# A change to a kernel

A Trainium2 kernel in raw Bass. Each change is traced through the code before it is run; then its result is given, and at the end why.

## The inputs

From the reference program:

~~~python
kernel_name = 'mk_gnn_preln_d2_gnn_r64_1d6bbd'
~~~

The reference program's inputs, by name, type and shape:

~~~text
x: float32 [50000, 128]
src: int32 [12500]
dst: int32 [12500]
edge_attr_128: float32 [12500, 128]
L0_gnn_W1: float32 [128, 512]
L0_gnn_b1: float32 [512]
L0_gnn_W2: float32 [512, 128]
L0_gnn_b2: float32 [128]
L0_gnn_gamma: float32 [128]
L0_gnn_beta: float32 [128]
L1_gnn_mw1: float32 [256, 128]
L1_gnn_mb1: float32 [128]
L1_gnn_uw1: float32 [256, 128]
L1_gnn_ub1: float32 [128]
L1_gnn_uw2: float32 [128, 128]
L1_gnn_ub2: float32 [128]
~~~

## The kernel

This version passes the check below. Parts that the changes do not touch are left out, as marked.

~~~python
from contextlib import ExitStack
import concourse.bass as bass
from concourse import mybir
F32 = mybir.dt.float32
I32 = mybir.dt.int32
BF16 = mybir.dt.bfloat16
ALU = mybir.AluOpType
ACT = mybir.ActivationFunctionType
AX_X = mybir.AxisListType.X
P = 128
G = 7
GR = G * P
BODY = 4
EPS = 1e-5
FAR = 1 << 17
MAGIC = 1597463007.0
CHAIN = 16
SRC, DST, DENSE = "src", "dst", "dense"
def plan(n_edge_groups, n_dense_groups):
    first = [SRC, DENSE] * n_edge_groups
    gap = [DENSE] * 4
    second = [DST, DENSE] * n_edge_groups
# ... lines 23 to 28 left out
        lo, hi = start + lag + (BODY if start == 0 else 0), start + len(part) - ahead
# ... lines 30 to 35 left out
    def __init__(self, s, body=None, bodies=1):
        self.s, self.body, self.bodies = s, body, bodies
    def at(self, f, back=0):
        q = self.s - back
        if self.body is None:
            return f(q)
        step = f(q + BODY) - f(q)
        assert f(q + (self.bodies - 1) * BODY) == f(q) + (self.bodies - 1) * step
        return f(q) + (self.body * step if step else 0)
def gnn_program(nc, x, e, src_t, dst_t, prev_t, keys, after, ident, edge_no, w1, b1, w2, b2, gamma, beta,
                mw1, mb1, uw1, ub1, uw2, ub2, out):
    N, D = x.shape
    NT = src_t.shape[1]
    NE = NT * P
    NG = NT // G
    HID = w1.shape[1]
    HC = HID // P
    ND = -(-N // GR)
    assert D == P and NT % G == 0 and NG % 2 == 0
    kinds, loops, src_span = plan(NG, ND)
    NQ = len(kinds)
    MEET = src_span + 1
    TICKS = NQ + 8
    def is_kind(q, *which):
        return 0 <= q < NQ and kinds[q] in which
    def exists(q):
        return 0 <= q < NQ
    def count(q, *which):
        return sum(k in which for k in kinds[:max(q + 1, 0)])
    def number(q):
        return count(q, kinds[q]) - 1
    def x_loads(q):
        return sum(16 for i in range(q % 4, q + 1, 4) if kinds[i] == DENSE)
    def x_gathers(q):
        return 16 * G * ((count(q, SRC, DST) - 1) // 2 + 1)
    def wait_x(eng, t, x_loaded, x_gathered, back=0):
        q = t.s - back
        if kinds[q] == DENSE:
            eng.wait_ge(x_loaded[q % 4], t.at(x_loads, back))
        else:
            eng.wait_ge(x_gathered[(count(q, SRC, DST) - 1) % 2], t.at(x_gathers, back))
    def ring(q, each=16):
        return (number(q) // 2 + 1) * each
    def stores(q, *which):
        return sum(16 for i in range(q % 2, min(q + 1, NQ), 2) if kinds[i] in which)
    def dense_row(q):
        n = number(q)
        return 0 if n == 0 else N - GR * (ND - n)
    def run(eng, step, first, ticks, loops, meets={}):
        s = first
        for lo, hi in [*loops, (ticks, ticks)]:
            for s in range(s, lo):
                if s in meets:
                    meets[s]()
                step(Tick(s))
            if hi > lo:
                with eng.Fori(0, (hi - lo) // BODY) as body:
                    for u in range(BODY):
                        step(Tick(lo + u, body, (hi - lo) // BODY))
            s = hi
    ctx = ExitStack()
    with ctx:
        def sb(name, shape, dt=F32):
            return ctx.enter_context(nc.sbuf_tensor(name, shape, dt))
        def sem(name):
            return ctx.enter_context(nc.semaphore(name))
        def sems(name, n):
            return [sem(f"{name}_{i}") for i in range(n)]
        def tiles(name, n):
            return [sb(f"{name}_{i}", [P, G, D]) for i in range(n)]
        v_d = nc.dram_tensor("v_scratch", (NE + P, D), F32).ap()
        m_d = nc.dram_tensor("msg_scratch", (NE + P, D), F32).ap()
        fix_d = nc.dram_tensor("sum_scratch", (NE, D), F32).ap()
        hs_d = nc.dram_tensor("h1_src_scratch", (NE, D), F32).ap()
        hd_d = nc.dram_tensor("h1_dst_scratch", (NE, D), F32).ap()
        zd_d = nc.dram_tensor("x1_h1_dst_scratch", (NE, D), F32).ap()
        slot_d = nc.dram_tensor("slot_of_node_scratch", (N, 1), I32).ap()
        X = tiles("x_in", 4)
        XB = tiles("x_beta", 4)
        W = tiles("work", 4)
        Z = tiles("x1", 4)
        H1 = tiles("h1", 2)
        ZH = tiles("x1_h1", 2)
        Y = tiles("y", 2)
        HT = tiles("h1T", 2)
        S1 = tiles("silu", 2)
        E = tiles("e_in", 2)
        V = tiles("v", 2)
        VG = [sb(f"v_window_{i}", [P, G + 1, D]) for i in range(2)]
        KR = [sb(f"key_row_{i}", [P, GR], I32) for i in range(2)]
        EQ = sb("equal", [P, G + 1, 2 * P])
        KC = sb("key_col_group", [P, G + 1])
        UT = sb("uT", [P, GR])
        HD = sb("hidden", [P, HC, GR])
        IX = [sb(f"gather_index_{i}", [P, G], I32) for i in range(2)]
        MX = [sb(f"map_index_{i}", [P, G], I32) for i in range(2)]
        MV = [sb(f"map_value_{i}", [P, G], I32) for i in range(2)]
        ST = [sb(f"stats_{i}", [P, 3, G, 6]) for i in range(2)]
        RS = [sb(f"rstd_{i}", [P, 3, G]) for i in range(2)]
        NB = [sb(f"minus_mean_rstd_{i}", [P, 3, G]) for i in range(2)]
        CS = sb("chain", [P, 8, 3, G])
# ... lines 137 to 139 left out
        RB = sb("relu_b1", [P, HC, P])
        CR = sb("c_row", [P, D])
        GM = sb("gamma_row", [P, D])
        BT = sb("beta_row", [P, D])
        MW = sb("MW1", [P, 2, D])
        UW = sb("UW1", [P, 2, D])
        U2 = sb("UW2", [P, D])
        UB = sb("UB1", [P, 1])
        ID = sb("ident", [P, P])
        BR = sb("bias_rows", [3, 3, D])
        BS = sb("bias_rest", [3, 3, 3, D])
        BH = sb("bias_high", [3, 3, 3, D], BF16)
        B3 = sb("bias_parts", [3, 3, 4, D], BF16)
        ONE3 = sb("ones3", [3, P], BF16)
        ONES = sb("ones", [P, P])
        SRCI = sb("src_index", [P, NT], I32)
        DSTI = sb("dst_key", [P, NT + 1], I32)
        PRVI = sb("prev_key", [P, NT], I32)
        ENO = sb("edge_number", [P, NT], I32)
        KCF = sb("key_col", [P, NT + 1])
        PKF = sb("prev_key_f", [P, NT])
        ENF = sb("edge_number_f", [P, NT])
        LEAD = sb("leader", [P, NT])
        DGI = sb("dst_gather_index", [P, NT], I32)
        LIX = sb("leader_index", [P, NT], I32)
        SLOT = sb("slot_of_src", [P, NT], I32)
        BAD = sb("bad", [P, 4])
        FST = sb("first_of_key", [P, NT])
        FM = sb("first_in_chunk", [P, 1])
        AFT = sb("edges_to_the_end", [P, NT])
        ZERO = sb("zeros", [3, 512], BF16)
        SINK = sb("sink", [1, 1])
        BADI = sb("bad_i", [1, 1], I32)
        FARI = sb("far", [80, N // 80], I32)
        PS = [ctx.enter_context(nc.psum_tensor(f"ps{i}", [P, 1024], F32)) for i in range(4)]
        HALVES = ((0, 512), (512, GR))
        def flat(t):
            return t[:].rearrange("p t d -> p (t d)")
        def each(row):
            return row[:].unsqueeze(1).broadcast_to([P, G, D])
        def edge_rows(d, row, n=G):
            return d[bass.ds(row, n * P), :].rearrange("(t p) d -> p t d", p=P)
        def node_rows(d, row):
            return d[bass.ds(row, GR), :].rearrange("(p t) d -> p t d", t=G)
# ... lines 184 to 202 left out
        x_loaded = sems("x_loaded", 4)
        x_gathered = sems("x_gathered", 2)
# ... lines 205 to 217 left out
        window_loaded = sems("window_loaded", 2)
        kc_done = sem("kc_done")
        eq_done = sem("eq_done")
        seg_done = sem("seg_done")
        ut_done = sem("ut_done")
        hid_mm = sem("hid_mm")
        hid_act = sem("hid_act")
        agg_mm = sem("agg_mm")
        t_done = sem("t_done")
        ht_done = sem("ht_done")
        u_done = sem("u_done")
        silu_done = sem("silu_done")
        y_mm = sem("y_mm")
        y_done = sem("y_done")
# ... lines 232 to 264 left out
        def equal_tiles(dve, row):
            for j in range(G + 1):
                lo, hi = max(j - 1, 0) * P, min(j + 1, G) * P
                at = P if j == 0 else 0
                ins = dve.tensor_scalar(EQ[:, j, at:at + hi - lo], row[:, lo:hi], KC[:, j:j + 1], None, ALU.is_equal)
            return ins
        def neighbour_sums(pe, ps, rows):
            for u in range(G):
                own = u * P, (u + 1) * P
                pe.matmul(ps[:, own[0]:own[1]], rows[:, u, :], EQ[:, u, P:2 * P],
                          start=(u * P % 512 == 0), stop=False, skip_group_check=True)
                ins = pe.matmul(ps[:, own[0]:own[1]], rows[:, u + 1, :], EQ[:, u + 1, 0:P],
                                start=False, stop=True, skip_group_check=True)
            return ins
        def bias(pe, ps, which):
            for lo, hi in HALVES:
                pe.matmul(ps[:, lo:hi], ONE3[:], B3[:, which].rearrange("k t d -> k (t d)")[:, 0:hi - lo],
                          start=True, stop=False, skip_group_check=True)
        def take_waits(pool):
            pool.tensor_tensor(SINK[:], ONES[0:1, 0:1], ONES[0:1, 0:1], ALU.mult)
        EDGE_TICKS = NG + 3
        edge_loops = [(4, 4 + (NG - 4) // BODY * BODY)]
        def group(t, back=0):
            return t.at(lambda q: q, back), 0 <= t.s - back < NG
# ... lines 289 to 328 left out
        def messages_pe(pe):
            pe.wait_ge(ht_done, ND)
            pe.wait_ge(hid_act, HC * NG)
            pe.wait_ge(silu_done, ND)
            pe.wait_ge(y_done, ND)
            pe.wait_ge(g_done, NQ)
            def step(t):
                s = t.s
                i, there = group(t)
                if there:
                    k = s % 2
                    pe.wait_ge(over[k], t.at(lambda q: 16 * G * (q // 2 + 1)))
                    pe.wait_ge(ms_in[k], t.at(lambda q: 16 * (q // 2 + 1)))
                    if s >= 1:
                        pe.wait_ge(mh_done, i)
                    for u in range(G):
                        pe.transpose(PS[0][:, u * P:(u + 1) * P], X[k][:, u, :], ID[:])
                    if s >= 1:
                        pe.wait_ge(me_done, i)
                    for u in range(G):
                        ins = pe.transpose(PS[1][:, u * P:(u + 1) * P], E[k][:, u, :], ID[:])
                    ins.then_inc(mt_done, 1)
                i, there = group(t, 1)
                if there:
                    k = (s - 1) % 2
                    if s >= 3:
                        pe.wait_ge(msg_done, i - 1)
                    bias(pe, PS[2 + k], 1)
                    pe.wait_ge(mh_done, i + 1)
                    pe.wait_ge(me_done, i + 1)
                    for u in range(G):
                        own = PS[2 + k][:, u * P:(u + 1) * P]
                        pe.matmul(own, HT[k][:, u, :], MW[:, 0, :], start=False, stop=False, skip_group_check=True)
                        ins = pe.matmul(own, S1[k][:, u, :], MW[:, 1, :], start=False, stop=True, skip_group_check=True)
                    ins.then_inc(mm_done, 1)
            run(pe, step, 0, EDGE_TICKS, edge_loops)
        def messages_act(act):
            act.wait_ge(u_done, ND)
            for k in range(2):
                act.wait_ge(y_stored[k], 16 * (ND // 2))
            def step(t):
                s = t.s
                i, there = group(t)
                if there:
                    act.wait_ge(mt_done, i + 1)
                    if s >= 2:
                        act.wait_ge(mm_done, i - 1)
                    act.copy(flat(HT[s % 2]), PS[0][:, 0:GR]).then_inc(mh_done, 1)
                i, there = group(t, 2)
                if there:
                    act.wait_ge(mm_done, i + 1)
                    if s >= 4:
                        act.wait_ge(msg_stored[s % 2], t.at(lambda q: 16 * (q // 2), 2))
                    act.activation(flat(Y[s % 2]), PS[2 + s % 2][:, 0:GR], ACT.Silu).then_inc(msg_done, 1)
            run(act, step, 0, EDGE_TICKS, edge_loops)
        def messages_vector(dve):
            dve.wait_ge(y_mm, ND)
            def step(t):
                s = t.s
                i, there = group(t)
                if there:
                    dve.wait_ge(mt_done, i + 1)
                    if s >= 2:
                        dve.wait_ge(mm_done, i - 1)
                    dve.tensor_copy(flat(S1[s % 2]), PS[1][:, 0:GR]).then_inc(me_done, 1)
            run(dve, step, 0, EDGE_TICKS, edge_loops)
# ... lines 395 to 440 left out
        def update_act(act):
            def step(t):
                s = t.s
                i, there = group(t)
                if there:
                    k = s % 2
                    act.wait_ge(us_done, i + 1)
                    if s >= 2:
                        act.wait_ge(um_done, i - 1)
                    act.copy(flat(W[k]), PS[0][:, 0:GR]).then_inc(ua_done, 1)
                i, there = group(t, 1)
                if there:
                    k = (s - 1) % 2
                    act.wait_ge(um_done, i + 1)
                    if s >= 3:
                        act.wait_ge(uy_mm, i - 1)
                    act.activation(flat(S1[k]), PS[2][:, 0:GR], ACT.Silu, bias=UB[:, 0:1], scale=1.0).then_inc(usilu_done, 1)
            run(act, step, 0, EDGE_TICKS, edge_loops)
# ... lines 459 to 522 left out
        def flagged(eng):
            return eng.value_load(BADI[0:1, 0:1])
        SETS = 1 + NT
        def leaders_sync(sp):
            sp.wait_ge(flag_ready, 1)
            with sp.If(flagged(sp)):
                with sp.Fori(0, NG) as c:
                    sp.wait_ge(first_done, c * (3 * NT) + 1)
                    sp.dma_start(KR[0][:], keys[bass.ds(c * GR, GR)].partition_broadcast(P)).then_inc(first_in, 16)
                    sp.dma_start(UT[:], after[bass.ds(c * GR, GR)].partition_broadcast(P)).then_inc(first_in, 16)
        def leaders_vector(dve):
            product = flat(EQ)[:, 0:GR]
            with dve.If(flagged(dve)):
                dve.memset(FST[:], 0.0).then_inc(first_done, 1)
                dve.wait_ge(first_done, 1)
                with dve.Fori(0, NG) as c:
                    with dve.Fori(0, NT) as i:
# ... lines 540 to 547 left out
                        dve.wait_ge(first_done, n + 2)
                        dve.tensor_tensor(FST[:, bass.ds(i, 1)], FST[:, bass.ds(i, 1)], FM[:], ALU.max).then_inc(first_done, 1)
                        dve.wait_ge(first_done, n + 3)
                dve.tensor_scalar(AFT[:], ENO[:], -1.0, float(NE), ALU.mult, ALU.add).then_inc(first_ends, 1)
# ... lines 552 to 554 left out
        def sums_sync(sp, layer):
            rows = (v_d, m_d)[layer]
            with sp.If(flagged(sp)):
                with sp.Fori(0, NG) as i:
                    sp.dma_start(KR[0][:], keys[bass.ds(i * GR, GR)].partition_broadcast(P)).then_inc(targets[layer], 16)
                    with sp.Fori(0, NG) as j:
                        sp.wait_ge(targets[layer], i * 32 + 16)
                        sp.wait_ge(sums_mm[layer], i * SETS + j * G + 1)
                        sp.dma_start(VG[0][:, 0:G, :], edge_rows(rows, j * GR)).then_inc(source_in[layer], 16)
                    sp.wait_ge(sums_done[layer], i + 1)
                    sp.dma_start(edge_rows(fix_d, i * GR), V[0][:]).then_inc(targets[layer], 16)
                sp.wait_ge(targets[layer], NG * 32)
                sp.dma_start(rows[0:NE, :], fix_d).then_inc(sums_moved[layer], 16)
                sp.wait_ge(sums_moved[layer], 16)
        def sums_pe(pe, layer):
            with pe.If(flagged(pe)):
                with pe.Fori(0, NG) as i:
                    pe.wait_ge(targets[layer], i * 32 + 16)
                    for lo, hi in HALVES:
                        ins = pe.matmul(PS[1][:, lo:hi], ONE3[:], ZERO[:, 0:hi - lo], start=True, stop=False,
                                        skip_group_check=True)
                    ins.then_inc(sums_mm[layer], 1)
                    with pe.Fori(0, NG) as j:
                        pe.wait_ge(source_in[layer], (i * NG + j + 1) * 16)
                        for v in range(G):
                            pe.wait_ge(sums_equal[layer], i * NT + j * G + v + 1)
                            for u in range(G):
                                ins = pe.matmul(PS[1][:, u * P:(u + 1) * P], HD[:, 0, u * P:(u + 1) * P], VG[0][:, v, :],
                                                start=False, stop=True, skip_group_check=True)
                            ins.then_inc(sums_mm[layer], 1)
                    pe.wait_ge(sums_done[layer], i + 1)
        def sums_vector(dve, layer):
            with dve.If(flagged(dve)):
                with dve.Fori(0, NG) as i:
                    with dve.Fori(0, NG) as j:
                        dve.wait_ge(targets[layer], i * 32 + 16)
                        dve.wait_ge(sums_mm[layer], i * SETS + j * G + 1)
                        dve.tensor_copy(KC[:], KCF[:, bass.ds(j * G, G + 1)]).then_inc(sums_key[layer], 1)
                        dve.wait_ge(sums_key[layer], i * (NG + 1) + j + 1)
                        for v in range(G):
                            dve.wait_ge(sums_mm[layer], i * SETS + j * G + v + 1)
                            dve.tensor_scalar(HD[:, 0, :], KR[0][:], KC[:, v:v + 1], None,
                                              ALU.is_equal).then_inc(sums_equal[layer], 1)
                    dve.wait_ge(sums_mm[layer], (i + 1) * SETS)
                    dve.wait_ge(sums_equal[layer], (i + 1) * NT)
                    dve.tensor_copy(KC[:, 0:G], LEAD[:, bass.ds(i * G, G)]).then_inc(sums_key[layer], 1)
                    dve.wait_ge(sums_key[layer], (i + 1) * (NG + 1))
                    for u in range(G):
                        ins = dve.tensor_scalar(V[0][:, u, :], PS[1][:, u * P:(u + 1) * P], KC[:, u:u + 1], None, ALU.mult)
                    ins.then_inc(sums_done[layer], 1)
                dve.wait_ge(sums_done[layer], NG)
        def setup_vector(dve):
            done = [0]
            def then(ins):
                done[0] += 1
                ins.then_inc(prep, 1)
                dve.wait_ge(prep, done[0])
# ... lines 612 to 645 left out
            then(dve.tensor_scalar(tmp3, LEAD[:], -float(FAR), float(FAR), ALU.mult, ALU.add))
            dve.tensor_tensor(LIX[:], tmp3, KCF[:, 0:NT], ALU.add).then_inc(ready, 1)
        SETUP_STEPS = 13
        block = ctx.enter_context(nc.Block())
        CONSTS = [(W1[:], w1), (W2[:], w2.rearrange("(c p) d -> p c d", p=P)),
# ... lines 651 to 656 left out
        TABLES = [(DSTI[:], dst_t), (PRVI[:], prev_t), (SRCI[:], src_t), (ENO[:], edge_no)]
        @block.sync
        def _(sp):
# ... lines 660 to 667 left out
            def step(t):
                s = t.s
                if is_kind(s + 3, DENSE):
                    if s >= 1:
                        sp.wait_ge(h_done, t.at(lambda q: q + 1, 1))
                        sp.wait_ge(x_beta, t.at(lambda q: q + 1, 1))
                    sp.dma_start(X[(s + 3) % 4][:], node_rows(x, t.at(dense_row, -3))).then_inc(x_loaded[(s + 3) % 4], 16)
                if is_kind(s + 3, SRC):
                    n = number(s + 3)
# ... lines 677 to 679 left out
                if is_kind(s + 3, DST):
                    n = number(s + 3)
                    if n >= 2:
                        sp.wait_ge(seg_done, t.at(lambda q: number(q) - 1, -3))
                    row = t.at(lambda q: number(q) * GR, -3)
                    sp.dma_start(VG[n % 2][:], edge_rows(v_d, row, G + 1)).then_inc(window_loaded[n % 2], 16)
                    sp.dma_start(KR[n % 2][:], keys[bass.ds(row, GR)].partition_broadcast(P)).then_inc(window_loaded[n % 2], 16)
                if is_kind(s - 2, SRC):
                    n = number(s - 2)
                    sp.wait_ge(v_done, t.at(lambda q: number(q) + 1, 2))
                    sp.dma_start(edge_rows(v_d, t.at(lambda q: number(q) * GR, 2)), V[n % 2][:]).then_inc(v_stored[n % 2], 16)
                if is_kind(s - 5, SRC, DST):
                    sp.wait_ge(h1_done, t.at(lambda q: q + 1, 5))
                    to = hs_d if kinds[s - 5] == SRC else hd_d
                    sp.dma_start(edge_rows(to, t.at(lambda q: number(q) * GR, 5)), H1[(s - 5) % 2][:]).then_inc(h1_stored[(s - 5) % 2], 16)
                if is_kind(s - 6, DST):
                    n = number(s - 6)
                    sp.wait_ge(zh_done, t.at(lambda q: number(q) + 1, 6))
                    sp.dma_start(edge_rows(zd_d, t.at(lambda q: number(q) * GR, 6)), ZH[n % 2][:]).then_inc(zh_stored[n % 2], 16)
                if is_kind(s - 8, DENSE):
                    n = number(s - 8)
                    sp.wait_ge(y_done, t.at(lambda q: number(q) + 1, 8))
                    if n == 1:
                        sp.wait_ge(y_stored[0], 16)
                    sp.dma_start(node_rows(out, t.at(dense_row, 8)), Y[n % 2][:]).then_inc(y_stored[n % 2], 16)
            def meet():
                for n in range(2):
                    sp.wait_ge(v_stored[n], 16 * (NG // 2))
                sp.wait_ge(slots_cleared, 48)
                sums_sync(sp, 0)
            run(sp, step, -3, TICKS + 1, loops, {0: lambda: leaders_sync(sp), MEET: meet})
            for n in range(2):
                sp.wait_ge(y_stored[n], 16 * (ND // 2))
            sp.wait_ge(h1_stored[0], stores(NQ, SRC, DST))
            for n in range(2):
                sp.wait_ge(zh_stored[n], 16 * (NG // 2))
            messages_sync(sp)
            sp.wait_ge(seg_done, NG)
            sp.wait_ge(eq_done, NG)
            sums_sync(sp, 1)
            update_sync(sp)
        @block.gpsimd
        def _(pool):
# ... lines 723 to 732 left out
            def step(t):
                s = t.s
                if exists(s - 1):
                    wait_x(pool, t, x_loaded, x_gathered, 1)
                    if s >= 5:
                        pool.wait_ge(z_done, t.at(lambda q: q - 3, 1))
# ... lines 739 to 742 left out
                if is_kind(s + 3, SRC, DST):
                    n = count(s + 3, SRC, DST) - 1
                    index = SRCI if kinds[s + 3] == SRC else DGI
                    pool.tensor_copy(IX[n % 2][:], index[:, bass.ds(t.at(lambda q: number(q) * G, -3), G)]).then_inc(index_done, 1)
                    if s >= 1:
                        pool.wait_ge(h_done, t.at(lambda q: q + 1, 1))
                        pool.wait_ge(x_beta, t.at(lambda q: q + 1, 1))
                    pool.wait_ge(index_done, t.at(lambda q: count(q, SRC, DST), -3))
                    take_waits(pool)
                    for u in range(G):
                        pool.indirect_dma_start(
                            out=X[(s + 3) % 4][:, u, :], out_offset=None, in_=x,
                            in_offset=bass.IndirectOffsetOnAxis(ap=IX[n % 2][:, u:u + 1], axis=0),
                            bounds_check=last_node, oob_is_err=False).then_inc(x_gathered[n % 2], 16)
                if is_kind(s - 5, DST):
                    n = number(s - 5)
                    pool.wait_ge(h1_done, t.at(lambda q: q + 1, 5))
                    if n >= 2:
                        pool.wait_ge(zh_stored[n % 2], t.at(lambda q: ring(q) - 16, 5))
                    pool.tensor_tensor(ZH[n % 2][:], Z[(s - 5) % 4][:], H1[(s - 5) % 2][:], ALU.add).then_inc(zh_done, 1)
                if is_kind(s, SRC):
                    n = number(s)
                    if s == 0:
                        pool.wait_ge(slots_cleared, 48)
                    if n >= 2:
                        pool.wait_ge(slots_set[n % 2], t.at(lambda q: ring(q, 16 * G) - 16 * G))
                    pool.tensor_copy(MX[n % 2][:], LIX[:, bass.ds(t.at(lambda q: number(q) * G), G)]).then_inc(map_index_done, 1)
                    pool.tensor_copy(MV[n % 2][:], ENO[:, bass.ds(t.at(lambda q: number(q) * G), G)]).then_inc(map_index_done, 1)
                    pool.wait_ge(map_index_done, t.at(lambda q: 2 * count(q, SRC)))
                    take_waits(pool)
                    for u in range(G):
                        pool.indirect_dma_start(
                            out=slot_d, out_offset=bass.IndirectOffsetOnAxis(ap=MX[n % 2][:, u:u + 1], axis=0),
                            in_=MV[n % 2][:, u:u + 1], in_offset=None,
                            bounds_check=last_node, oob_is_err=False).then_inc(slots_set[n % 2], 16)
                if is_kind(s, DST):
                    n = number(s)
                    if n == 0:
                        for k in range(2):
                            pool.wait_ge(slots_set[k], 16 * G * (NG // 2))
                    pool.tensor_copy(MX[n % 2][:], SRCI[:, bass.ds(t.at(lambda q: number(q) * G), G)]).then_inc(map_index_done, 1)
                    if n >= 2:
                        pool.wait_ge(slot_kept, t.at(lambda q: number(q) - 1))
                    pool.wait_ge(map_index_done, t.at(lambda q: 2 * NG + count(q, DST)))
                    take_waits(pool)
                    for u in range(G):
                        pool.indirect_dma_start(
                            out=MV[n % 2][:, u:u + 1], out_offset=None, in_=slot_d,
                            in_offset=bass.IndirectOffsetOnAxis(ap=MX[n % 2][:, u:u + 1], axis=0),
                            bounds_check=last_node, oob_is_err=False).then_inc(slots_got[n % 2], 16)
                if is_kind(s - 1, DST):
                    n = number(s - 1)
                    pool.wait_ge(slots_got[n % 2], t.at(lambda q: ring(q, 16 * G), 1))
                    pool.tensor_copy(SLOT[:, bass.ds(t.at(lambda q: number(q) * G, 1), G)], MV[n % 2][:]).then_inc(slot_kept, 1)
            run(pool, step, -3, TICKS, loops)
            messages_pool(pool, last_edge)
            update_pool(pool, last_node)
        @block.scalar
        def _(act):
            act.wait_ge(ready, 1)
            def step(t):
# ... lines 804 to 814 left out
                if exists(s - 2):
# ... lines 816 to 819 left out
                    ins.then_inc(n_done, 1)
                def hidden(c, back):
                    act.wait_ge(hid_mm, t.at(lambda q: number(q) * HC + c + 1, back))
                    if number(s - back) >= 1:
                        act.wait_ge(agg_mm, t.at(lambda q: (number(q) - 1) * HC + c + 1, back))
                    act.activation(HD[:, c, :], PS[1][:, 0:GR], ACT.Relu, bias=B1[:, c:c + 1], scale=1.0).then_inc(hid_act, 1)
                if is_kind(s, DST):
                    hidden(2, 0)
                if is_kind(s - 5, DENSE):
                    n = number(s - 5)
                    act.wait_ge(u_done, t.at(lambda q: number(q) + 1, 5))
                    if n >= 2:
                        act.wait_ge(y_mm, t.at(lambda q: number(q) - 1, 5))
                    act.activation(flat(S1[n % 2]), PS[0][:, 0:GR], ACT.Silu, bias=UB[:, 0:1], scale=1.0).then_inc(silu_done, 1)
                if is_kind(s + 1, DST):
                    act.wait_ge(seg_done, t.at(lambda q: number(q) + 1, -1))
                    if number(s + 1) >= 1:
                        act.wait_ge(hid_mm, t.at(lambda q: number(q) * HC, -1))
                    act.copy(UT[:], PS[1][:, 0:GR]).then_inc(ut_done, 1)
                    hidden(0, -1)
                    hidden(1, -1)
                if is_kind(s, DST):
                    hidden(3, 0)
                if exists(s - 4):
                    q = s - 4
                    act.wait_ge(z_done, t.at(lambda q: q + 1, 4))
                    if is_kind(q - 2, DST):
                        act.wait_ge(zh_done, t.at(lambda q: number(q) + 1, 6))
                    if is_kind(q - 2, DENSE):
                        act.wait_ge(y_mm, t.at(lambda q: number(q) + 1, 6))
                    if is_kind(q - 2, SRC, DST):
                        act.wait_ge(h1_stored[q % 2], t.at(lambda q: stores(q, SRC, DST), 6))
                    for u in range(G):
                        ins = act.activation(H1[q % 2][:, u, :], Z[q % 4][:, u, :], ACT.Relu,
                                             bias=nb[:, 2, u:u + 1], scale=rs[:, 2, u:u + 1])
                    ins.then_inc(h1_done, 1)
            run(act, step, -1, TICKS, loops)
            messages_act(act)
            update_act(act)
        @block.tensor
        def _(pe):
            pe.wait_ge(prep, SETUP_STEPS)
            pe.matmul(PS[1][:, 0:1], ONES[:], BAD[:, 0:1], start=True, stop=True)
# ... lines 863 to 867 left out
            def step(t):
                s = t.s
                def hidden(c, back):
                    if c == 0:
                        pe.wait_ge(ut_done, t.at(lambda q: number(q) + 1, back))
                    else:
                        pe.wait_ge(hid_act, t.at(lambda q: number(q) * HC + c, back))
                    for lo, hi in HALVES:
                        ins = pe.matmul(PS[1][:, lo:hi], W1[:, c * P:(c + 1) * P], UT[:, lo:hi], start=True, stop=True)
                    ins.then_inc(hid_mm, 1)
                def aggregate(c, back):
                    if c == 0:
                        if number(s - back) >= 1:
                            pe.wait_ge(g_done, t.at(lambda q: q - 1, back))
                        bias(pe, PS[3], 0)
                    pe.wait_ge(hid_act, t.at(lambda q: number(q) * HC + c + 1, back))
                    for u in range(G):
                        ins = pe.matmul(PS[3][:, u * P:(u + 1) * P], HD[:, c, u * P:(u + 1) * P], W2[:, c, :],
                                        start=False, stop=(c == HC - 1), skip_group_check=True)
                    ins.then_inc(agg_mm, 1)
                dense = is_kind(s - 5, DENSE)
                if is_kind(s - 1, DST):
                    aggregate(2, 1)
                    aggregate(3, 1)
                if dense:
                    pe.wait_ge(h1_done, t.at(lambda q: q + 1, 5))
                    if number(s - 5) >= 1:
                        pe.wait_ge(silu_done, t.at(lambda q: number(q), 5))
                    for u in range(G):
                        ins = pe.transpose(PS[0][:, u * P:(u + 1) * P], H1[(s - 5) % 2][:, u, :], ID[:])
                    ins.then_inc(t_done, 1)
                if is_kind(s, DST):
                    hidden(2, 0)
                if dense:
                    pe.wait_ge(ht_done, t.at(lambda q: number(q) + 1, 5))
                    for lo, hi in HALVES:
                        ins = pe.matmul(PS[0][:, lo:hi], UW[:, 0, :], flat(HT[number(s - 5) % 2])[:, lo:hi], start=True, stop=True)
                    ins.then_inc(u_done, 1)
                if is_kind(s, DST):
                    hidden(3, 0)
                if dense:
                    n = number(s - 5)
                    if n >= 1:
                        pe.wait_ge(y_done, t.at(lambda q: number(q), 5))
                    bias(pe, PS[2], 2)
                    for rows in (Z[(s - 5) % 4], H1[(s - 5) % 2]):
                        for lo, hi in HALVES:
                            pe.matmul(PS[2][:, lo:hi], ID[:], flat(rows)[:, lo:hi], start=False, stop=False,
                                      skip_group_check=True)
                    pe.wait_ge(silu_done, t.at(lambda q: number(q) + 1, 5))
                    for u in range(G):
                        ins = pe.matmul(PS[2][:, u * P:(u + 1) * P], S1[n % 2][:, u, :], U2[:],
                                        start=False, stop=True, skip_group_check=True)
                    ins.then_inc(y_mm, 1)
                if is_kind(s, DST):
                    aggregate(0, 0)
                    aggregate(1, 0)
                if is_kind(s + 1, DST):
                    n = number(s + 1)
                    pe.wait_ge(window_loaded[n % 2], t.at(lambda q: ring(q, 32), -1))
                    pe.wait_ge(eq_done, t.at(lambda q: number(q) + 1, -1))
                    if n >= 1:
                        pe.wait_ge(hid_act, t.at(lambda q: number(q) * HC, -1))
                    neighbour_sums(pe, PS[1], VG[n % 2]).then_inc(seg_done, 1)
                    hidden(0, -1)
                    hidden(1, -1)
            run(pe, step, -1, TICKS, loops, {MEET: lambda: sums_pe(pe, 0)})
            messages_pe(pe)
            for sem_, n in ((me_done, NG), (msg_done, NG)):
                pe.wait_ge(sem_, n)
            sums_pe(pe, 1)
            update_pe(pe)
        @block.vector
        def _(dve):
            setup_vector(dve)
            def chain(t, k):
                s = t.s
                if not 0 <= s - 1 < NQ + 4:
                    return
                st, rs, nb = ST[(s - 1) % 2], RS[(s - 1) % 2], NB[(s - 1) % 2]
                total, diff, m2, sq, var, r, a, b = (CS[:, i] for i in range(8))
                need = {0: 0, 1: 0, 2: 0, 3: 2, 4: 4, 5: 5}.get(k, k)
                if need:
                    dve.wait_ge(chain_done, t.at(lambda q: CHAIN * q + need, 1))
                if k == 0:
                    if s >= 2:
                        dve.wait_ge(chain_done, t.at(lambda q: CHAIN * q, 1))
                    dve.wait_ge(st_done, t.at(lambda q: q + 1, 1))
                    if s >= 3:
                        last = 7 if exists(s - 7) else 5 if exists(s - 5) else 3
                        dve.wait_ge({7: h1_done, 5: n_done, 3: h_done}[last], t.at(lambda q: q + 1, last))
                if k == 0:
                    ins = dve.tensor_tensor(total, st[:, :, :, 1], st[:, :, :, 4], ALU.add)
                elif k == 1:
                    ins = dve.tensor_tensor(diff, st[:, :, :, 1], st[:, :, :, 4], ALU.subtract)
                elif k == 2:
                    ins = dve.scalar_tensor_tensor(out=m2, in0=st[:, :, :, 2], scalar=EPS * D, in1=st[:, :, :, 5],
                                                   op0=ALU.add, op1=ALU.add)
                elif k == 3:
                    ins = dve.scalar_tensor_tensor(out=sq, in0=diff, scalar=0.25, in1=diff, op0=ALU.mult, op1=ALU.mult)
                elif k == 4:
                    ins = dve.scalar_tensor_tensor(out=var, in0=m2, scalar=1.0 / D, in1=sq, op0=ALU.mult, op1=ALU.add)
                elif k == 5:
                    ins = dve.tensor_scalar(r.bitcast(I32), var.bitcast(I32), -0.5, MAGIC, ALU.mult, ALU.add)
                elif k < 15:
                    if k % 3 == 0:
                        ins = dve.tensor_tensor(a, r, r, ALU.mult)
                    elif k % 3 == 1:
                        ins = dve.scalar_tensor_tensor(out=b, in0=var, scalar=-0.5, in1=a, op0=ALU.mult, op1=ALU.mult)
                    else:
                        ins = dve.scalar_tensor_tensor(out=rs[:] if k == 14 else r, in0=b, scalar=1.5, in1=r,
                                                       op0=ALU.add, op1=ALU.mult)
                else:
                    ins = dve.scalar_tensor_tensor(out=nb[:], in0=total, scalar=-0.5, in1=rs[:], op0=ALU.mult, op1=ALU.mult)
                ins.then_inc(chain_done, 1)
            def step(t):
                s = t.s
                stats = None
                chain(t, 0)
                chain(t, 1)
                chain(t, 2)
                if exists(s):
                    wait_x(dve, t, x_loaded, x_gathered)
                for u in range(G):
                    if exists(s):
                        stats = dve.bn_stats(ST[s % 2][:, 0, u, :], X[s % 4][:, u, :])
                    chain(t, 3 + u)
                if is_kind(s + 1, DST):
                    n = number(s + 1)
                    dve.tensor_copy(KC[:], KCF[:, bass.ds(t.at(lambda q: number(q) * G, -1), G + 1)]).then_inc(kc_done, 1)
                    dve.wait_ge(window_loaded[n % 2], t.at(lambda q: ring(q, 32), -1))
                    if n >= 1:
                        dve.wait_ge(seg_done, t.at(lambda q: number(q), -1))
                    dve.wait_ge(kc_done, t.at(lambda q: number(q) + 1, -1))
                    ins = equal_tiles(dve, KR[n % 2])
                    ins.then_inc(eq_done, 1)
                if exists(s - 2):
                    w = W[(s - 2) % 4]
                    dve.wait_ge(h_done, t.at(lambda q: q + 1, 2))
                    if is_kind(s - 2, SRC):
                        n = number(s - 2)
                        dve.wait_ge(e_loaded[n % 2], t.at(ring, 2))
                        if n >= 2:
                            dve.wait_ge(v_stored[n % 2], t.at(lambda q: ring(q) - 16, 2))
                        dve.tensor_tensor(V[n % 2][:], w[:], E[n % 2][:], ALU.add).then_inc(v_done, 1)
                    if is_kind(s - 2, DST):
                        dve.wait_ge(agg_mm, t.at(lambda q: (number(q) + 1) * HC, 2))
                        dve.tensor_tensor(flat(w), flat(w), PS[3][:, 0:GR], ALU.add).then_inc(g_done, 1)
                    else:
                        dve.tensor_tensor(w[:], w[:], each(CR), ALU.add).then_inc(g_done, 1)
                chain(t, 10)
                chain(t, 11)
                if exists(s - 2):
                    dve.wait_ge(g_done, t.at(lambda q: q + 1, 2))
                for u in range(G):
                    if exists(s - 2):
                        stats = dve.bn_stats(ST[s % 2][:, 1, u, :], W[(s - 2) % 4][:, u, :])
                    if u < 4:
                        chain(t, 12 + u)
                    if u == 4 and exists(s - 4):
                        dve.wait_ge(mul_done, t.at(lambda q: q + 1, 4))
                        dve.wait_ge(x_beta, t.at(lambda q: q + 1, 4))
                        if s >= 8:
# ... lines 1031 to 1033 left out
                            if is_kind(s - 8, DENSE):
                                dve.wait_ge(y_mm, t.at(lambda q: number(q) + 1, 8))
                        dve.tensor_tensor(Z[s % 4][:], W[s % 4][:], XB[s % 4][:], ALU.add).then_inc(z_done, 1)
                if exists(s - 4):
                    dve.wait_ge(z_done, t.at(lambda q: q + 1, 4))
                    for u in range(G):
                        stats = dve.bn_stats(ST[s % 2][:, 2, u, :], Z[s % 4][:, u, :])
                if stats is not None:
                    stats.then_inc(st_done, 1)
                if is_kind(s - 6, DENSE):
                    n = number(s - 6)
                    dve.wait_ge(t_done, t.at(lambda q: number(q) + 1, 6))
                    if n >= 2:
                        dve.wait_ge(u_done, t.at(lambda q: number(q) - 1, 6))
                    dve.tensor_copy(flat(HT[n % 2]), PS[0][:, 0:GR]).then_inc(ht_done, 1)
                if is_kind(s - 7, DENSE):
                    n = number(s - 7)
                    dve.wait_ge(y_mm, t.at(lambda q: number(q) + 1, 7))
                    if n >= 2:
                        dve.wait_ge(y_stored[n % 2], t.at(lambda q: ring(q) - 16, 7))
                    dve.tensor_copy(flat(Y[n % 2]), PS[2][:, 0:GR]).then_inc(y_done, 1)
            run(dve, step, -1, TICKS, loops, {MEET + 1: lambda: sums_vector(dve, 0)})
            messages_vector(dve)
            dve.wait_ge(agg_mm, HC * NG)
            sums_vector(dve, 1)
            update_vector(dve)
def kernel(x, src, dst, edge_attr_128, L0_gnn_W1, L0_gnn_b1, L0_gnn_W2, L0_gnn_b2, L0_gnn_gamma, L0_gnn_beta,
           L1_gnn_mw1, L1_gnn_mb1, L1_gnn_uw1, L1_gnn_ub1, L1_gnn_uw2, L1_gnn_ub2):
# ... lines 1062 to 1075 left out
    def by_tile(a):
        return np.ascontiguousarray(a.reshape(-1, P).T)
    arrays = {
        "x": x, "e": e_p, "src_t": by_tile(src_p), "dst_t": by_tile(keys), "prev_t": by_tile(prev), "keys": keys,
        "after": np.arange(padded, 0, -1, dtype=np.float32), "ident": np.eye(P, dtype=np.float32), "edge_no": by_tile(np.arange(padded, dtype=np.int32)),
# ... lines 1081 to 1085 left out
    aps = [nc.dram_tensor(k, a.shape, mybir.dt.from_np(a.dtype), kind="ExternalInput").ap() for k, a in arrays.items()]
    out = nc.dram_tensor("out", (n, d), F32, kind="ExternalOutput").ap()
# ... lines 1088 to 1091 left out
~~~

## The check

Each version is built for the chip and then run in the instruction-level simulator with its race detector on. The run must end, and the outputs must be finite and agree with the reference within bounds. A version can fail by a data race, a semaphore race, a deadlock, NaN or inf, wrong values, a read of memory that it has not written, or a refusal by the build. The simulator fills memory that was never written with NaN and refuses most reads of bytes that still belong to an earlier tile. The race detector takes semaphore waits and drains, with what follows from them, as order. Queue order serves between TensorE's matmuls and transposes, except in the row-tile case below; on another engine it does not order a compute instruction's write after an earlier compute instruction's read, whatever the distance. It also counts as data races, when nothing orders them, two engines on one PSUM bank and 32-partition quadrant, reads included; two matmuls from different row tiles of one tiling mode into one bank and quadrant; and two Pool instructions in which different Q7 cores both read or both write the same 16 partitions, the cores being counted from each operand's start partition. A wait on an engine's compute instruction covers its earlier compute instructions. Most reads of SBUF or PSUM bytes last written under another tensor's name are refused, padding included.

## Change 1, to the kernel above

~~~diff
--- before.py
+++ after.py
@@ -823,23 +823,22 @@
                     if number(s - back) >= 1:
                         act.wait_ge(agg_mm, t.at(lambda q: (number(q) - 1) * HC + c + 1, back))
                     act.activation(HD[:, c, :], PS[1][:, 0:GR], ACT.Relu, bias=B1[:, c:c + 1], scale=1.0).then_inc(hid_act, 1)
-                if is_kind(s, DST):
-                    hidden(2, 0)
+                if is_kind(s + 1, DST):
+                    hidden(2, -1)
                 if is_kind(s - 5, DENSE):
                     n = number(s - 5)
                     act.wait_ge(u_done, t.at(lambda q: number(q) + 1, 5))
                     if n >= 2:
                         act.wait_ge(y_mm, t.at(lambda q: number(q) - 1, 5))
                     act.activation(flat(S1[n % 2]), PS[0][:, 0:GR], ACT.Silu, bias=UB[:, 0:1], scale=1.0).then_inc(silu_done, 1)
+                if is_kind(s + 2, DST):
+                    act.wait_ge(seg_done, t.at(lambda q: number(q) + 1, -2))
+                    if number(s + 2) >= 1:
+                        act.wait_ge(hid_mm, t.at(lambda q: number(q) * HC, -2))
+                    act.copy(UT[:], PS[1][:, 0:GR]).then_inc(ut_done, 1)
+                    hidden(0, -2)
                 if is_kind(s + 1, DST):
-                    act.wait_ge(seg_done, t.at(lambda q: number(q) + 1, -1))
-                    if number(s + 1) >= 1:
-                        act.wait_ge(hid_mm, t.at(lambda q: number(q) * HC, -1))
-                    act.copy(UT[:], PS[1][:, 0:GR]).then_inc(ut_done, 1)
-                    hidden(0, -1)
-                    hidden(1, -1)
-                if is_kind(s, DST):
-                    hidden(3, 0)
+                    hidden(3, -1)
                 if exists(s - 4):
                     q = s - 4
                     act.wait_ge(z_done, t.at(lambda q: q + 1, 4))
@@ -853,6 +852,8 @@
                         ins = act.activation(H1[q % 2][:, u, :], Z[q % 4][:, u, :], ACT.Relu,
                                              bias=nb[:, 2, u:u + 1], scale=rs[:, 2, u:u + 1])
                     ins.then_inc(h1_done, 1)
+                if is_kind(s + 2, DST):
+                    hidden(1, -2)
             run(act, step, -1, TICKS, loops)
             messages_act(act)
             update_act(act)
@@ -885,11 +886,27 @@
                         ins = pe.matmul(PS[3][:, u * P:(u + 1) * P], HD[:, c, u * P:(u + 1) * P], W2[:, c, :],
                                         start=False, stop=(c == HC - 1), skip_group_check=True)
                     ins.then_inc(agg_mm, 1)
-                dense = is_kind(s - 5, DENSE)
-                if is_kind(s - 1, DST):
-                    aggregate(2, 1)
-                    aggregate(3, 1)
-                if dense:
+                if is_kind(s + 1, DST):
+                    hidden(2, -1)
+                if is_kind(s - 6, DENSE):
+                    n = number(s - 6)
+                    if n >= 1:
+                        pe.wait_ge(y_done, t.at(lambda q: number(q), 6))
+                    bias(pe, PS[2], 2)
+                    for rows in (Z[(s - 6) % 4], H1[(s - 6) % 2]):
+                        for lo, hi in HALVES:
+                            pe.matmul(PS[2][:, lo:hi], ID[:], flat(rows)[:, lo:hi], start=False, stop=False,
+                                      skip_group_check=True)
+                    pe.wait_ge(silu_done, t.at(lambda q: number(q) + 1, 6))
+                    for u in range(G):
+                        ins = pe.matmul(PS[2][:, u * P:(u + 1) * P], S1[n % 2][:, u, :], U2[:],
+                                        start=False, stop=True, skip_group_check=True)
+                    ins.then_inc(y_mm, 1)
+                if is_kind(s + 1, DST):
+                    hidden(3, -1)
+                if is_kind(s, DST):
+                    aggregate(2, 0)
+                if is_kind(s - 5, DENSE):
                     pe.wait_ge(h1_done, t.at(lambda q: q + 1, 5))
                     if number(s - 5) >= 1:
                         pe.wait_ge(silu_done, t.at(lambda q: number(q), 5))
@@ -897,40 +914,24 @@
                         ins = pe.transpose(PS[0][:, u * P:(u + 1) * P], H1[(s - 5) % 2][:, u, :], ID[:])
                     ins.then_inc(t_done, 1)
                 if is_kind(s, DST):
-                    hidden(2, 0)
-                if dense:
+                    aggregate(3, 0)
+                if is_kind(s - 5, DENSE):
                     pe.wait_ge(ht_done, t.at(lambda q: number(q) + 1, 5))
                     for lo, hi in HALVES:
                         ins = pe.matmul(PS[0][:, lo:hi], UW[:, 0, :], flat(HT[number(s - 5) % 2])[:, lo:hi], start=True, stop=True)
                     ins.then_inc(u_done, 1)
-                if is_kind(s, DST):
-                    hidden(3, 0)
-                if dense:
-                    n = number(s - 5)
+                if is_kind(s + 1, DST):
+                    aggregate(0, -1)
+                    aggregate(1, -1)
+                if is_kind(s + 2, DST):
+                    n = number(s + 2)
+                    pe.wait_ge(window_loaded[n % 2], t.at(lambda q: ring(q, 32), -2))
+                    pe.wait_ge(eq_done, t.at(lambda q: number(q) + 1, -2))
                     if n >= 1:
-                        pe.wait_ge(y_done, t.at(lambda q: number(q), 5))
-                    bias(pe, PS[2], 2)
-                    for rows in (Z[(s - 5) % 4], H1[(s - 5) % 2]):
-                        for lo, hi in HALVES:
-                            pe.matmul(PS[2][:, lo:hi], ID[:], flat(rows)[:, lo:hi], start=False, stop=False,
-                                      skip_group_check=True)
-                    pe.wait_ge(silu_done, t.at(lambda q: number(q) + 1, 5))
-                    for u in range(G):
-                        ins = pe.matmul(PS[2][:, u * P:(u + 1) * P], S1[n % 2][:, u, :], U2[:],
-                                        start=False, stop=True, skip_group_check=True)
-                    ins.then_inc(y_mm, 1)
-                if is_kind(s, DST):
-                    aggregate(0, 0)
-                    aggregate(1, 0)
-                if is_kind(s + 1, DST):
-                    n = number(s + 1)
-                    pe.wait_ge(window_loaded[n % 2], t.at(lambda q: ring(q, 32), -1))
-                    pe.wait_ge(eq_done, t.at(lambda q: number(q) + 1, -1))
-                    if n >= 1:
-                        pe.wait_ge(hid_act, t.at(lambda q: number(q) * HC, -1))
+                        pe.wait_ge(hid_act, t.at(lambda q: number(q) * HC, -2))
                     neighbour_sums(pe, PS[1], VG[n % 2]).then_inc(seg_done, 1)
-                    hidden(0, -1)
-                    hidden(1, -1)
+                    hidden(0, -2)
+                    hidden(1, -2)
             run(pe, step, -1, TICKS, loops, {MEET: lambda: sums_pe(pe, 0)})
             messages_pe(pe)
             for sem_, n in ((me_done, NG), (msg_done, NG)):
@@ -986,21 +987,6 @@
                 chain(t, 0)
                 chain(t, 1)
                 chain(t, 2)
-                if exists(s):
-                    wait_x(dve, t, x_loaded, x_gathered)
-                for u in range(G):
-                    if exists(s):
-                        stats = dve.bn_stats(ST[s % 2][:, 0, u, :], X[s % 4][:, u, :])
-                    chain(t, 3 + u)
-                if is_kind(s + 1, DST):
-                    n = number(s + 1)
-                    dve.tensor_copy(KC[:], KCF[:, bass.ds(t.at(lambda q: number(q) * G, -1), G + 1)]).then_inc(kc_done, 1)
-                    dve.wait_ge(window_loaded[n % 2], t.at(lambda q: ring(q, 32), -1))
-                    if n >= 1:
-                        dve.wait_ge(seg_done, t.at(lambda q: number(q), -1))
-                    dve.wait_ge(kc_done, t.at(lambda q: number(q) + 1, -1))
-                    ins = equal_tiles(dve, KR[n % 2])
-                    ins.then_inc(eq_done, 1)
                 if exists(s - 2):
                     w = W[(s - 2) % 4]
                     dve.wait_ge(h_done, t.at(lambda q: q + 1, 2))
@@ -1015,6 +1001,12 @@
                         dve.tensor_tensor(flat(w), flat(w), PS[3][:, 0:GR], ALU.add).then_inc(g_done, 1)
                     else:
                         dve.tensor_tensor(w[:], w[:], each(CR), ALU.add).then_inc(g_done, 1)
+                if exists(s):
+                    wait_x(dve, t, x_loaded, x_gathered)
+                for u in range(G):
+                    if exists(s):
+                        stats = dve.bn_stats(ST[s % 2][:, 0, u, :], X[s % 4][:, u, :])
+                    chain(t, 3 + u)
                 chain(t, 10)
                 chain(t, 11)
                 if exists(s - 2):
@@ -1040,11 +1032,20 @@
                         stats = dve.bn_stats(ST[s % 2][:, 2, u, :], Z[s % 4][:, u, :])
                 if stats is not None:
                     stats.then_inc(st_done, 1)
-                if is_kind(s - 6, DENSE):
-                    n = number(s - 6)
-                    dve.wait_ge(t_done, t.at(lambda q: number(q) + 1, 6))
+                if is_kind(s + 2, DST):
+                    n = number(s + 2)
+                    dve.tensor_copy(KC[:], KCF[:, bass.ds(t.at(lambda q: number(q) * G, -2), G + 1)]).then_inc(kc_done, 1)
+                    dve.wait_ge(window_loaded[n % 2], t.at(lambda q: ring(q, 32), -2))
+                    if n >= 1:
+                        dve.wait_ge(seg_done, t.at(lambda q: number(q), -2))
+                    dve.wait_ge(kc_done, t.at(lambda q: number(q) + 1, -2))
+                    ins = equal_tiles(dve, KR[n % 2])
+                    ins.then_inc(eq_done, 1)
+                if is_kind(s - 5, DENSE):
+                    n = number(s - 5)
+                    dve.wait_ge(t_done, t.at(lambda q: number(q) + 1, 5))
                     if n >= 2:
-                        dve.wait_ge(u_done, t.at(lambda q: number(q) - 1, 6))
+                        dve.wait_ge(u_done, t.at(lambda q: number(q) - 1, 5))
                     dve.tensor_copy(flat(HT[n % 2]), PS[0][:, 0:GR]).then_inc(ht_done, 1)
                 if is_kind(s - 7, DENSE):
                     n = number(s - 7)
~~~

### Trace

1. The diff, in order.
 - ACT: `hidden(2)` and `hidden(3)` move from DST at `s` to DST at `s+1`. The UT copy and `hidden(0)` move from `s+1` to `s+2`. `hidden(1)` moves to `s+2`, after the H1 block. Touches PS[1], UT, HD, `ut_done`, `hid_act`.
 - PE: `hidden(2)`/`hidden(3)` go to `s+1` and `aggregate(2)`/`(3)` to `s`. `aggregate(0)`/`(1)` go to `s+1`, and window sums plus `hidden(0)`/`(1)` to `s+2`. The y block moves from DENSE `s-5` to `s-6`. Touches PS[0..3], HD, Z, H1, S1, `seg_done`, `hid_mm`, `agg_mm`, `y_mm`.
 - DVE: the `g` block moves before the X statistics. KC/EQ go to `s+2`, near the step's end. The HT copy goes from `s-6` to `s-5`.

2. Parity of the schedule. `plan` is partly left out. The printed lists alternate `[SRC, DENSE]` and `[DST, DENSE]` with four DENSE between them. The final SP wait is only on `h1_stored[0]` with `stores(NQ, SRC, DST)`, which fits SRC and DST standing at even q only. So DST groups are at least two ticks apart and DENSE fills the odd ticks of these stretches. This matters: with DST at q and q+1, the new PE order `hidden(3,-1)` before `aggregate(2,0)` would close a cycle through `agg_mm`. With even q those calls never name two neighbouring groups in one step.

3. PE order for DST group n at q.
 - Step q-2: `aggregate(2)`, transposes, `aggregate(3)` (aggregates of n-1), u matmul, sums(n), `hidden(0)`, `hidden(1)`.
 - Step q-1: `hidden(2)`, y of q-7, `hidden(3)`, `aggregate(0)`, `aggregate(1)`.
 - Step q: `aggregate(2)`, transposes, `aggregate(3)`.
 - ACT, step q-2: silu, UT copy, `hidden(0)`, H1, `hidden(1)`. Step q-1: `hidden(2)`, `hidden(3)`, H1.
 Both engines keep the order 0,1,2,3 for one group, so the counts `number*HC + c` still name the same chunks.

4. PS[1], UT and HD. For n=0: sums raise `seg_done` to 1, ACT copies UT, `ut_done` 1, PE chunk 0, `hid_mm` 1, ACT relu, `hid_act` 1, PE chunk 1 after `hid_act>=1`, and so on to 4. For n=1: sums wait `hid_act>=4`, the UT copy waits `hid_mm>=4`, and ACT chunk 0 waits `agg_mm>=1`. Chunk 2 of n=1 waits `agg_mm>=3`, raised by `aggregate(2,0)` in PE step q-2, while ACT asks in step q-1. The last group uses the same formula. Each overwrite has its wait, so bank sharing on PS[1] is ordered.

5. Can ACT and PE block each other through the late `hidden(1)`? In step q-2 ACT does H1 of q-6 first. It needs `z_done` from DVE step q-2 and, by the slot two before, `zh_done` if that was DST, `h1_stored` if it was SRC or DST, and `y_mm` if it was DENSE. None needs PE's chunk 1 or 2. PE chunk 2 waits `hid_act>=4n+2`, raised at the end of ACT step q-2. In step q-1 ACT's H1 waits `y_mm` for the DENSE slot two before, which PE computes in that same step q-1. PE reaches it after `hidden(2)`, which needs only the previous ACT step, and ACT's `hidden(3)` comes after y on PE. No cycle.

6. y on PE at `s-6`. It waits `y_done` for the DENSE slot at s-8 (DVE step s-1) and `silu_done` for s-6 (ACT step s-1). H1[(s-6)%2] is overwritten by the ACT block for q=s-4, which has `is_kind(q - 2, DENSE)` and the `y_mm` wait. Z[(s-6)%4] is overwritten by DVE at step s+2, with `y_mm` for its s-8. S1[n%2] is protected by ACT's `y_mm` wait of `number(q)-1`. DVE reads PS[2] at `s-7` after `y_mm`, one tick later than the matmul. With `TICKS = NQ + 8` the last y, at q+6, fits.

7. HT at `s-5` and PS[0]. DVE step s waits `t_done` from PE step s. Before those transposes PE needs `hid_act>=4n+3` from ACT step s-1, and `h1_done` for s-5 from ACT step s-1. Does ACT step s-1 need something later on DVE? The chain's reuse wait, `last = 7` on `h1_done`, indicates that ACT step s-1 consumes the chain of DVE step s. That chain ends at `chain(t, 12 + u)`, u=3, before the HT copy. PE then waits `ht_done` before the u matmul, and transposes wait the previous `silu_done`. HT reuse has `u_done >= number-1`. The PS[0] handovers therefore stay ordered.

8. PS[3] and the moved `g`. `aggregate(0,-1)` in PE step q-1 waits `g_done >= q-1`, which is `g` of slot q-2 in DVE step q. That `g` needs `agg_mm >= 4n`, raised in PE step q-2, and `h_done` from ACT step q-2. It now precedes `wait_x` and the rest of the chain in step q, so it does not wait on PE step q-1. W is read for statistics only after `g_done >= q+1`. Closed by those two waits.

9. KC and EQ. DVE overwrites KC at the end of step q for n+1, where step q-2 read it for n. The `seg_done` wait comes after the KC copy, and DVE queue order alone does not serve for write after read. Between them stand DVE's own `chain_done`, `g_done` and `z_done` waits on later DVE instructions, and a wait covers an engine's earlier ones. EQ is overwritten only after `seg_done >= n`, which is group n-1's reads for group n. RAW is held by `kc_done` and `window_loaded`; SP loads at `s+3`, still one tick before use at `s+2`.

10. ST after the reorder. ST[s%2] slot 0 overwrites what the chain of step s-1 read. `chain(t, 0)` with `chain_done >= CHAIN*q` still runs first in the step, so this ordering survives.

11. The meet. With first = 2·NG slots, the last v store is SP step 2·NG, and the first DST at 2·NG+4 loads its window at 2·NG+1. MEET must lie between, so it is 2·NG+1 if the printed lists are joined directly. The new first use on PE and DVE is step 2·NG+2 = MEET+1, after `sums_pe` (at MEET) and after `sums_vector` (at MEET+1, before its step). If flagged, would DVE step MEET wait on PE step MEET, which stands behind `sums_pe`? MEET-5 is even, so no HT copy occurs there; Z's `y_mm` concerns MEET-8, done at PE step MEET-2. No cycle.

12. Loop bodies. New offsets are +2 and -6, inside the range +3 to -8 already used by SP. In the alternating stretches the period of four slots holds two DST or two DENSE, so `n % 2` is constant per unrolled position there. `at` asserts linearity, and the loop limits are partly left out.

13. Operands and tail. No new operand forms appear. `messages_pe` still waits `hid_act`, `y_done` and `g_done` totals, and `messages_vector` still waits `y_mm >= ND` before writing S1.

14. Weighing. No fault was found. The riskiest new access is y's later read of H1 against ACT's rewrite in the same tick, closed by ACT's `y_mm` wait for `q - 2`. The next is the same-tick `t_done`/`ht_done` exchange, closed by the chain ending before the HT copy. The remaining doubt sits in the left-out plan and pool lines. The forecast is a pass.

Verdict before the run: it passes the check (chance of passing: 85 in 100).

### Result

The version deadlocked.

~~~text
DeadlockException: Deadlock detected!
simulate(): machine quiescent with 16 timeline(s) still parked — deadlock:
  Core 0: DVE waits for PE, PE waits for ACT, ACT waits for DVE.
  The program has branches, so an instruction said to be still to come may never run.
  Core 0: DVE is stuck at I-9062 (EventSemaphore, just before kernel.py:1049): t_done (Sem156) is 14 and must be >= 15. PE I-4823 (Matmult, kernel.py:914) would add 1, but comes 9 instructions after I-4813, where PE is stuck; 27 more instructions would add to it.
  Core 0: PE is stuck at I-4813 (Matmult, kernel.py:877): hid_act (Sem154) is 6 and must be >= 7. ACT I-2990 (Activation, kernel.py:825) would add 1, but comes 16 instructions after I-2972, where ACT is stuck; 25 more instructions would add to it.
  Core 0: ACT is stuck at I-2972 (EventSemaphore, just before kernel.py:812): chain_done (Sem139) is 528 and must be >= 544. DVE I-9067 (TensorTensor, kernel.py:961) would add 1, but comes 3 instructions after I-9062, where DVE is stuck; 559 more instructions would add to it.
  C
~~~

## Trying a fix

DVE (`t_done` 14, needs 15) stands at the HT copy of dense number 14. PE (`hid_act` 6, needs 7) stands at chunk 3 of DST number 1. ACT (`chain_done` 528, needs 544 = 16 * 34) stands at a step's top. The message's tail is cut. The counts put DVE in step 33 at slot 28, likely the gap's first, even DENSE. PE step 33 runs `hidden(3, -1)` before those transposes; its `hidden(2, -1)` activation sits in ACT step 33, behind DVE step 34's chain. Moving the copy to `s - 5` closed the circle. A repair must take it off same-step transposes. Reordering PE alone leaves a twin: y(28) waits for Y copy(27), behind HT copy(29), whose transposes follow y(28). The copy at `s - 6` cures both.

~~~diff
--- before.py
+++ after.py
@@ -1042,9 +1042,9 @@
                     ins = equal_tiles(dve, KR[n % 2])
                     ins.then_inc(eq_done, 1)
-                if is_kind(s - 5, DENSE):
-                    n = number(s - 5)
-                    dve.wait_ge(t_done, t.at(lambda q: number(q) + 1, 5))
+                if is_kind(s - 6, DENSE):
+                    n = number(s - 6)
+                    dve.wait_ge(t_done, t.at(lambda q: number(q) + 1, 6))
                     if n >= 2:
-                        dve.wait_ge(u_done, t.at(lambda q: number(q) - 1, 5))
+                        dve.wait_ge(u_done, t.at(lambda q: number(q) - 1, 6))
                     dve.tensor_copy(flat(HT[n % 2]), PS[0][:, 0:GR]).then_inc(ht_done, 1)
                 if is_kind(s - 7, DENSE):
~~~

DVE step 33 now copies slot 27, transposed in PE step 32, so step 34's chain can run and release ACT, then PE chunk 3. Slot 28 is copied at the end of DVE step 34, and Y copy(27) follows without needing transposes(29). The PE u matmul again waits for the next DVE step, whose earlier waits reach only older PE steps. Counts and buffers stay the same. Left-out ACT and pool lines, or a race hidden by the deadlock, remain the risk. Chance of passing: 84 in 100.

The patched version passed the check.

The pass confirms that returning the HT copy to `s - 6` clears the deadlock, and no race or wrong value shows behind it; the patched version was not run on a chip. The twin cycle is read from code, not run. The line of ACT's `chain_done` wait is left out; the message gives its count and places it before the activation that PE needs. The patch cures the fault and gives up only the HT move. The try's "A repair must take it off same-step transposes" is too strong: by the printed lines, PE's transposes placed ahead of `hidden(3, -1)`, together with a Y copy placed ahead of the HT copy, would open both cycles with the HT copy left at `s - 5`. The twin also needs the transposes to stay behind y, so "Reordering PE alone leaves a twin" does not hold for a PE order that puts them ahead of y.

## Why change 1 failed

The rule is plain semaphore logic: a wait must not depend on an increment that its own engine issues later. A chip would hang too: the Trainium skill's page on debugging hangs lists unsatisfiable semaphore waits as a cause (not run).

Before the change the HT copy stood one DVE step after the transposes, and PE issued the transposes ahead of `hidden(2, 0)`.

The trace in hindsight. Step 7 went wrong: "Before those transposes PE needs `hid_act>=4n+3` from ACT step s-1". That is true of `aggregate(2, 0)` in step q. In step q-1 the same count is asked by `hidden(3, -1)`, and ACT raises it in that very step. Step 2 had placed DENSE at odd slots in the alternating stretches, and the later steps did not test the even DENSE slots of the gap, although `gap = [DENSE] * 4` is printed. With those, `is_kind(s + 1, DST)` and `is_kind(s - 5, DENSE)` hold together, at s=33 and s=35 if NG is 14, as the counts suggest.

Step 6 is false in the gap as well: "the DENSE slot at s-8 (DVE step s-1)". For slot 28 the previous DENSE is slot 27, s-7, copied in DVE step s, in the failing version after the HT wait. Step 3's list for step q-1 leaves out the transposes of slot q-6, which is DENSE for q=34 and q=36. Step 8's "it does not wait on PE step q-1" is false there too: for q=34 the `g` of slot 32 stands in DVE step 34, behind step 33's HT copy, which waits on the transposes of PE step 33. In the patched version that copy takes slot 27, transposed a PE step earlier. Step 14's "No fault was found" falls with these.

To carry over. When a software-pipelined schedule is re-staged, run the cross-engine waits at the seams where the slot pattern changes, not only in the alternating stretches. A consumer moved into its producer's own step must not wait on work that needs, directly or through another engine, something the consumer's engine issues later.
